# A change to a kernel

A Trainium2 kernel in raw Bass. Each change is traced through the code before it is run; then its result is given, and at the end why.

## The inputs

From the reference program:

~~~python
kernel_name = 'mk_xattn_ffn_d4_seqx_r8_81bec6'
~~~

The reference program's inputs, by name, type and shape:

~~~text
x: float32 [32, 128, 128]
ctx_1024: float32 [32, 128, 128]
fside_Bx16_0: float32 [32, 16]
mask_BxS2_if0: int32 [32, 128]
L0_xattn_w_q: float32 [128, 128]
L0_xattn_b_q: float32 [128]
L0_xattn_w_k: float32 [128, 128]
L0_xattn_b_k: float32 [128]
L0_xattn_w_v: float32 [128, 128]
L0_xattn_b_v: float32 [128]
L0_xattn_w_out: float32 [128, 128]
L0_xattn_b_out: float32 [128]
L0_ffn_w_freq_real: float32 [128, 128]
L0_ffn_w_freq_imag: float32 [128, 128]
L0_ffn_bias: float32 [128]
L1_xattn_Wk: float32 [128, 128]
L1_xattn_bk: float32 [128]
L1_xattn_Wv: float32 [128, 128]
L1_xattn_bv: float32 [128]
L1_xattn_Wq: float32 [128, 128]
L1_xattn_bq: float32 [128]
L1_xattn_Woff: float32 [80, 128]
L1_xattn_boff: float32 [80]
L1_xattn_Wo: float32 [128, 128]
L1_xattn_bo: float32 [128]
L1_ffn_gate_w: float32 [8, 128]
L1_ffn_w_up: float32 [8, 384, 128]
L1_ffn_w_down: float32 [8, 128, 192]
L1_ffn_sg_gate: float32 [192, 128]
L1_ffn_sg_up: float32 [192, 128]
L1_ffn_sg_down: float32 [128, 192]
L2_xattn_ln1_w: float32 [128]
L2_xattn_ln1_b: float32 [128]
L2_xattn_ln2_w: float32 [128]
L2_xattn_ln2_b: float32 [128]
L2_xattn_Wq: float32 [128, 1024]
L2_xattn_Wkv: float32 [128, 2048]
L2_xattn_Wout: float32 [1024, 128]
L2_ffn_router_w: float32 [128, 8]
L2_ffn_router_b: float32 [8]
L2_ffn_w1: float32 [8, 128, 1024]
L2_ffn_w2: float32 [8, 512, 128]
L3_xattn_Wq: float32 [128, 128]
L3_xattn_bq: float32 [128]
L3_xattn_Wk: float32 [128, 128]
L3_xattn_bk: float32 [128]
L3_ffn_gate_w: float32 [64, 128]
L3_ffn_gate_bias: float32 [64]
L3_ffn_Wg: float32 [64, 88, 128]
L3_ffn_Wu: float32 [64, 88, 128]
L3_ffn_Wd: float32 [64, 128, 88]
L3_ffn_Sg: float32 [176, 128]
L3_ffn_Su: float32 [176, 128]
L3_ffn_Sd: float32 [128, 176]
~~~

## The kernel

This version passes the check below. Parts that the changes do not touch are left out, as marked.

~~~python
from contextlib import ExitStack
import numpy as np
import concourse.bass as bass
from concourse import mybir
F32 = mybir.dt.float32
BF16 = mybir.dt.bfloat16
I32 = mybir.dt.int32
U16 = mybir.dt.uint16
U32 = mybir.dt.uint32
ALU = mybir.AluOpType
ACT = mybir.ActivationFunctionType
X = mybir.AxisListType.X
ds = bass.ds
P = 128
B = 32
GB = 4
G = B // GB
GT = GB * P
# ... lines 19 to 21 left out
H = 16
# ... lines 23 to 26 left out
    def __init__(self, sem, per, earlier=0):
        self.sem, self.per, self.credit = sem, per, per + 1 + earlier
    def at(self, g, n):
        return g * self.per + (self.credit + n)
# ... lines 31 to 39 left out
def run_sequences(eng, step, chain=None, links=0):
    c = lambda g: (Chain(eng, chain, g, links),) if chain else ()
    with eng.Fori(0, G - 1) as g:
        cs = c(g)
        for b in range(1, GB + 1):
            step(g, b, *cs)
    cs = c(G - 1)
    for b in range(1, GB):
        step(G - 1, b, *cs)
def more(g, b):
    return not isinstance(g, int) or g * GB + b < B
# ... lines 51 to 62 left out
    def take(self, n, dt=F32):
        words = n if dt == F32 else (n + 1) // 2
        assert self.used + words <= self.words, (self.used, words, self.words)
        at = self.words - self.used - words if self.from_end else self.used
        v = self.tensor[:, at:at + words]
        self.used += words
        return v if dt == F32 else v.bitcast(dt)
# ... lines 70 to 73 left out
        self.psum = ctx.enter_context(nc.psum_tensor("psum", [P, 8 * 512], F32))
        self.bank = [self.psum[:, i * 512:(i + 1) * 512] for i in range(8)]
# ... lines 76 to 89 left out
    def shared_counter(self, name, per, loops, credit=CREDIT):
        if name not in self.shared_sems:
            self.shared_sems[name] = [self.sem(name), 0]
            if credit:
                self.credits.append(Counter(self.shared_sems[name][0], credit - 1))
        entry = self.shared_sems[name]
        c = Counter(entry[0], per)
        c.credit = credit + entry[1]
        entry[1] += per * loops
        return c
def take_stats(core, b):
    return core.nc.vector.bn_stats(core.ln_stat[:, ds(b * 6, 6)], core.x[:, ds(b * P, P)]).then_inc(core.ln_sems[0], 1)
def layernorm(core, src, start, dst_t, t_scale=None, t_bias=None, taken=False, twice=False, buffers=None):
# ... lines 103 to 113 left out
    st = stat.rearrange("p (b s) -> p b s", s=6)
# ... lines 115 to 124 left out
    def dve_moments(v):
        v.wait_ge(stats_done, (n + 1) * B)
        nc.vector.tensor_tensor(mean, st[:, :, 1], st[:, :, 4], ALU.add).then_inc(chain, 1)
        nc.vector.tensor_tensor(delta, st[:, :, 1], st[:, :, 4], ALU.subtract).then_inc(chain, 1)
        nc.vector.tensor_tensor(dev, st[:, :, 2], st[:, :, 5], ALU.add).then_inc(chain, 1)
# ... lines 130 to 164 left out
    def act(a):
        with a.Fori(0, G) as g:
            for half in range(2):
                a.wait_ge(turned.sem, turned.at(g, half + 1))
                out = dst_t[:, ds(g * GT + half * 2 * P, 2 * P)]
                if t_scale is None:
                    ins = nc.scalar.activation(out, core.bank[half][:, 0:2 * P], ACT.Copy)
                else:
                    ins = nc.scalar.activation(out, core.bank[half][:, 0:2 * P], ACT.Identity,
                                               bias=t_bias, scale=t_scale)
                ins.then_inc(copied.sem, 1)
    return dict(dve=dve, dve_stats=dve_stats, dve_moments=dve_moments, dve_normalise=dve_normalise,
                pool=pool, pe=pe, act=act), (copied.sem, copied.at(G, 0))
def stage_attention0(core, arena, start):
    nc, d, bank = core.nc, core.dram, core.bank
    DH, QUADS = P // H, H // GB
    SCALE = 1.0 / DH ** 0.5
    xnT, ctxT, x = core.xnT, core.ctxT, core.x
# ... lines 183 to 189 stand in the diff
    vm = arena.take(GB * H * 40)
    ones = arena.take(P)
    nm = arena.take(2 * H)
    nm2 = [arena.take(P, BF16) for _ in range(2)]
    nmT = [arena.take(P, BF16) for _ in range(2)]
    pT = [arena.take(GT) for _ in range(2 * QUADS)]
    rsum = arena.take(P)
    aoT = arena.take(P)
    w_in = core.sem("a0_w_in")
# ... lines 199 to 205 stand in the diff
    mx = core.shared_counter("att_mx", GB * QUADS, G)
    nms = core.shared_counter("att_nms", GB, G)
    nmt = core.shared_counter("att_nmt", GB, G)
    nmc = core.shared_counter("att_nmc", GB, G)
    st = core.shared_counter("att_st", GB * QUADS, G)
    ex = core.shared_counter("att_ex", GB * QUADS, G)
    av = core.shared_counter("att_av", GB, G)
    aon = core.shared_counter("att_aon", GB, G)
# ... lines 214 to 216 left out
    def load(s):
        s.dma_start(w, d["a0_w"]).then_inc(w_in, 16)
        s.dma_start(bqk, d["a0_bqk"]).then_inc(w_in, 16)
        s.dma_start(core.bias_all, d["bias_rows"]).then_inc(w_in, 16)
        s.dma_start(core.bf16_all.bitcast(U16), d["consts_bf16"]).then_inc(w_in, 16)
        s.dma_start(ctxT[:, :], d["ctxT"]).then_inc(w_in, 16)
    def pool(p):
        nc.gpsimd.memset(vm, 0.0).then_inc(ones_set, 1)
        nc.gpsimd.memset(ones, 0.0).then_inc(ones_set, 1)
        p.wait_ge(ones_set, 2)
        for r in range(4):
# ... lines 228 to 246 stand in the diff
    def dve(v):
# ... lines 248 to 253 stand in the diff
            for t in range(QUADS):
                nc.vector.tensor_reduce(n[:, t * 4:t * 4 + 4], bank[t][:, :].rearrange("p (h k) -> p h k", h=4),
                                        X, ALU.max, negate=True).then_inc(mx.sem, 1)
        def split_max(g, b, c):
            n = nm[:, b % 2 * H:b % 2 * H + H]
            v.wait_ge(nmt.sem, nmt.at(g, b - 1))
            v.wait_ge(mx.sem, mx.at(g, (b + 1) * QUADS))
            parts = nm2[b % 2].rearrange("p (j s h) -> p j s h", s=2, h=H)
            every = n.unsqueeze(1).to_broadcast([P, 4, H])
            c.link(nc.vector.tensor_copy(parts[:, :, 0, :], every))
            nc.vector.tensor_tensor(parts[:, :, 1, :], every, parts[:, :, 0, :], ALU.subtract).then_inc(nms.sem, 1)
# ... lines 265 to 267 left out
            v.wait_ge(yd.sem, yd.at(g, b))
            nc.vector.tensor_tensor(aoT, bank[6][:, 0:P], rsum, ALU.mult).then_inc(aon.sem, 1)
        def update(g, b):
            v.wait_ge(yd.sem, yd.at(g, b + 1))
            xs = x[:, ds((g * GB + b) * P, P)]
            nc.vector.tensor_tensor(xs, xs, bank[6][:, 2 * P:3 * P], ALU.add).then_inc(xd.sem, 1)
        def stats(g, b):
            v.wait_ge(xd.sem, xd.at(g, b + 1))
            take_stats(core, g * GB + b)
# ... lines 277 to 289 stand in the diff
        step(0, 0, c)
        run_sequences(v, step, chain, c.n)
        normalise(G - 1, GB - 1, Chain(v, chain, G - 1, chain.per - 1))
        update(G - 1, GB - 1)
        stats(G - 1, GB - 1)
    def pe(t):
        fns["pe"](t)
        t.wait_ge(w_in, 80)
        t.wait_ge(ln_sem, ln_n)
        def rows(j):
# ... lines 300 to 306 stand in the diff
                    ins = nc.tensor.matmul(bank[j][:, r * P:(r + 1) * P], qm[b % GB][rows(j), r * P:(r + 1) * P],
                                           kT[rows(j), b % GB * P:(b % GB + 1) * P], start=True, stop=True)
                    if r == 3:
                        ins.then_inc(nat.sem, 1)
        def turn_max(g, b):
# ... lines 312 to 318 stand in the diff
            quads = (2 * pair, 2 * pair + 1)
            for q in quads:
                nc.tensor.matmul(bank[4 + q % 2], kT[rows(q), b % GB * P:(b % GB + 1) * P], qm[b % GB][rows(q), :],
                                 start=True, stop=False)
            for r in range(4):
                for q in quads:
                    h = q * 4 + r
                    ins = nc.tensor.matmul(bank[4 + q % 2][:, r * P:(r + 1) * P],
                                           core.sel_head[rows(q), h * P:(h + 1) * P], nmT[b % 2][rows(q), :],
                                           start=False, stop=r == 3)
                    if r == 3:
                        ins.then_inc(st.sem, 1)
        def weigh(g, b):
            t.wait_ge(ex.sem, ex.at(g, (b + 1) * QUADS))
            t.wait_ge(ones_set, 6)
            t.wait_ge(aon.sem, aon.at(g, b))
            t.wait_ge(xd.sem, xd.at(g, b))
            for part in range(2):
                for r in range(4):
                    for q in range(QUADS):
                        weights = ones[:, r * 32:(r + 1) * 32] if part else \
                            vm[:, (b % GB * QUADS + q) * 160 + r * 32:(b % GB * QUADS + q) * 160 + (r + 1) * 32]
                        ins = nc.tensor.matmul(bank[6][rows(q), part * P:(part + 1) * P], weights,
                                               pT[b % 2 * QUADS + q][:, r * P:(r + 1) * P], start=r == 0, stop=r == 3)
            ins.then_inc(av.sem, 1)
        def project_out(g, b):
            t.wait_ge(aon.sem, aon.at(g, b + 1))
            nc.tensor.matmul(bank[6][:, 2 * P:3 * P], aoT, wo, start=True, stop=False)
            nc.tensor.matmul(bank[6][:, 2 * P:3 * P], core.ones_row, core.bias["a0_out"], start=False, stop=True) \
# ... lines 348 to 354 stand in the diff
            t.wait_ge(ct.sem, ct.at(g, b + 1))
            nc.tensor.matmul(bank[7][:, 3 * P:4 * P], cT[:, b % GB * P:(b % GB + 1) * P], wv, start=True, stop=False)
            nc.tensor.matmul(bank[7][:, 3 * P:4 * P], core.ones_row, core.bias["a0_v"], start=False, stop=True) \
                .then_inc(proj.sem, 1)
# ... lines 359 to 381 stand in the diff
        fns["act"](a)
        a.wait_ge(w_in, 80)
        a.wait_ge(ones_set, 6)
        def copy_max(g, b):
            a.wait_ge(nmt.sem, nmt.at(g, b + 1))
            a.wait_ge(st.sem, st.at(g, (b - 1) * QUADS))
            nc.scalar.activation(nmT[b % 2], bank[7][:, 0:P // 2].bitcast(BF16), ACT.Copy).then_inc(nmc.sem, 1)
        def exps(g, b, pair):
            a.wait_ge(st.sem, st.at(g, b * QUADS + 2 * pair + 2))
            for q in (2 * pair, 2 * pair + 1):
                a.wait_ge(av.sem, av.at(g, b - 1))
                nc.scalar.activation(pT[b % 2 * QUADS + q], bank[4 + q % 2], ACT.Exp, scale=SCALE).then_inc(ex.sem, 1)
        def copy_qkv(g, b):
# ... lines 395 to 403 stand in the diff
            nc.scalar.activation(out, bank[7][:, 3 * P:4 * P].rearrange("p (h e) -> p h e", h=H), ACT.Copy).then_inc(qkv.sem, 1)
        def step(g, b):
            exps(g, b, 0)
            copy_qkv(g, b + 2)
            exps(g, b, 1)
            if more(g, b + 1):
                copy_max(g, b + 1)
        copy_qkv(0, 0)
# ... lines 412 to 414 left out
        run_sequences(a, step)
    return dict(load=load, pool=pool, dve=dve, pe=pe, act=act), [(xd.sem, xd.at(G, 0))]
def stage_fourier_ffn(core, arena, start):
    nc, d, bank = core.nc, core.dram, core.bank
# ... lines 419 to 423 left out
    xT = arena.take(GT)
    fns, ln_done = layernorm(core, x, start, dst_t=xnT, taken=True)
    w_in = core.sem("f0_w_in")
# ... lines 427 to 432 left out
    def pool(p):
        fns["pool"](p)
        p.wait_ge(*ln_done)
        with p.Fori(0, G) as g:
            for half in range(2):
                p.wait_ge(yd.sem, yd.at(g, half - 1))
                nc.gpsimd.tensor_copy(xT[:, half * 2 * P:(half + 1) * 2 * P],
                                      xnT[:, ds(g * GT + half * 2 * P, 2 * P)]).then_inc(ct.sem, 1)
    def pe(t):
# ... lines 442 to 451 left out
        with t.Fori(0, G) as g:
            for half in range(2):
                t.wait_ge(ct.sem, ct.at(g, half + 1))
                t.wait_ge(xd.sem, xd.at(g, half - 1))
                for b in range(2):
                    out = bank[2 + half][:, b * P:(b + 1) * P]
                    nc.tensor.matmul(out, xT[:, (half * 2 + b) * P:(half * 2 + b + 1) * P], m, start=True, stop=False)
                    ins = nc.tensor.matmul(out, core.ones_row, core.bias["ffn0"], start=False, stop=True)
# ... lines 460 to 466 left out
    def dve(v):
        fns["dve"](v)
        with v.Fori(0, G) as g:
            for half in range(2):
                v.wait_ge(yd.sem, yd.at(g, half + 1))
                xs = x[:, ds(g * GT + half * 2 * P, 2 * P)]
# ... lines 473 to 477 left out
def run_lagged(step, eng, chain=None, links=0):
    c = lambda g: (Chain(eng, chain, g, links),) if chain else ()
    with eng.Fori(0, G - 2) as g:
        cs = c(g)
        for b in range(2, GB + 2):
            step(g, b, *cs)
        assert not chain or cs[0].n == links + chain.per, (cs[0].n, links, chain.per)
    cs = c(G - 2)
    for b in range(2, 2 * GB + 2):
        step(G - 2, b, *cs)
def stage_attention1(core, arena, start):
    nc, d, bank = core.nc, core.dram, core.bank
    x, xnT, ctxT = core.x, core.xnT, core.ctxT
    NK, DH = 5, P // H
# ... lines 492 to 504 left out
    qpT, qn = arena.take(GT), arena.take(GT)
    cT = arena.take(GT)
# ... lines 507 to 510 left out
    kvs = [arena.take(3 * GT, BF16) for _ in range(2)]
# ... lines 512 to 521 left out
    w_in, set_, pre = core.sem("a1_w_in"), core.sem("a1_set"), core.sem("a1_pre")
# ... lines 523 to 569 left out
    def pool(p):
        for sem, n in start:
# ... lines 572 to 583 left out
        def split_kv(g, b):
            p.wait_ge(kvd.sem, kvd.at(g, b + 1))
            k4 = parts(b)
            nc.gpsimd.tensor_tensor(k4[:, 1, 0], kvr, ones[:, 0:1].to_broadcast([P, 2 * P]), ALU.mult).then_inc(kvl.sem, 1)
            p.wait_ge(kvl.sem, kvl.at(g, 2 * b + 1))
            nc.gpsimd.tensor_tensor(k4[:, 2, 0], kvr, k4[:, 1, 0], ALU.subtract).then_inc(kvl.sem, 1)
        def step(g, b):
            if more(g, b + 2):
                turn_in(g, b + 2)
            if more(g, b + 1):
                split_kv(g, b + 1)
# ... lines 595 to 599 left out
        run_lagged(step, p)
# ... lines 601 to 607 left out
    def pe(t):
# ... lines 609 to 615 left out
        def project_q(g, b):
            nc.tensor.matmul(bank[6], wq, xnT[:, ds((g * GB + b) * P, GT)], start=True, stop=True).then_inc(qpj.sem, 1)
        def offsets(g, b):
            t.wait_ge(qpc.sem, qpc.at(g, b // GB + 1))
            for i in range(GB):
                out = bank[6][:, i * R:(i + 1) * R]
                nc.tensor.matmul(out, qpT[:, i * P:(i + 1) * P], woff, start=True, stop=False)
                ins = nc.tensor.matmul(out, core.ones_row, core.bias["a1_off"], start=False, stop=True)
# ... lines 624 to 629 left out
        def project_kv(g, b):
# ... lines 631 to 633 left out
            nc.tensor.matmul(out, core.ones_row, core.bias["a1_kv"], start=False, stop=True).then_inc(kvp.sem, 1)
# ... lines 635 to 671 left out
        def project_out(g, b):
            t.wait_ge(cxc.sem, cxc.at(g, b + 1))
            nc.tensor.matmul(bank[7][:, P:2 * P], cxT, wo, start=True, stop=False)
            nc.tensor.matmul(bank[7][:, P:2 * P], core.ones_row, core.bias["a1_out"], start=False, stop=True) \
                .then_inc(yd.sem, 1)
        def step(g, b):
            if not more(g, b):
                t.wait_ge(xd.sem, xd.at(g, b - 2))
                turn_ctx(g, b - 2)
                project_out(g, b - 2)
                return
            for m in range(OCTS):
                n = b * OCTS + m
                if more(g, (n + 2) // OCTS):
                    places(g, n + 2)
                sample(g, n)
                if m == 1 and more(g, b + 1):
                    t.wait_ge(offr.sem, offr.at(g, (b + 2) // GB + 1) if more(g, b + 2) else offr.at(G, 0))
                    t.wait_ge(qnc.sem, qnc.at(g, (b + 1) // 2 + 1))
                    project_kv(g, b + 1)
                if m == 1 and b >= 2:
                    turn_ctx(g, b - 2)
                if m == 3 and b >= 2:
                    project_out(g, b - 2)
                if m == 4 and b % GB == 1 and more(g, b + 3):
                    t.wait_ge(kvd.sem, kvd.at(g, b + 2))
                    project_q(g, b + 3)
                if m == 4 and b % 2 == 0 and more(g, b + 2):
                    t.wait_ge(kvd.sem, kvd.at(g, b + 2))
                    turn_q(g, b + 2)
                if m == 5 and more(g, b + 1):
                    t.wait_ge(xd.sem, xd.at(g, b - 1))
                    turn_rows(g, b + 1)
                if m == 6 and b % GB == 1 and more(g, b + 3):
                    offsets(g, b + 3)
# ... lines 707 to 717 left out
        run_lagged(step, t)
    def act(a):
# ... lines 720 to 722 left out
        def copy_q(g, b):
            a.wait_ge(qpj.sem, qpj.at(g, b // GB + 1))
            nc.scalar.activation(qpT, bank[6], ACT.Identity, bias=bq).then_inc(qpc.sem, 1)
# ... lines 726 to 756 left out
        def step(g, b):
            if not more(g, b):
                if more(g, b - 1):
                    copy_values(g, b - 1, NK - 1)
                    exps(g, b - 1)
                copy_ctx(g, b - 2)
                return
            for m in range(OCTS):
                if m not in DVE_OCTS:
                    onehot(g, b * OCTS + m)
                if m == 1 and b:
                    copy_values(g, b - 1, NK - 1)
                if m == 3 and b >= 2:
                    copy_ctx(g, b - 2)
                if m == 3 and b:
                    exps(g, b - 1)
                if m in (3, 5, 7, 9):
                    copy_values(g, b, (m - 3) // 2)
                if m == 4 and more(g, b + 1):
                    high_part(g, b + 1)
                if m == 6 and b % GB == 1 and more(g, b + 3):
                    copy_q(g, b + 3)
                if m == 6 and b % 2 == 0 and more(g, b + 2):
                    copy_qn(g, b + 2)
                if m == 7 and more(g, b + 1):
                    copy_rows(g, b + 1)
# ... lines 783 to 788 left out
        run_lagged(step, a)
    def dve(v):
# ... lines 791 to 804 left out
        def spread(row, g, b):
            return row[:, ds(g * GB + b, GB)].unsqueeze(2).to_broadcast([P, GB, R])
        def wrap_turns(g, b, c):
            v.wait_ge(off.sem, off.at(g, b // GB + 1))
            nc.vector.tensor_tensor(v3(t_), v3(bank[6][:, 0:GB * R]),
                                    ref.unsqueeze(1).to_broadcast([P, GB, R]), ALU.add).then_inc(offr.sem, 1)
            v.wait_ge(offr.sem, offr.at(g, b // GB + 1))
            c.link(nc.vector.tensor_tensor(t_, t_, token.to_broadcast([P, GB * R]), ALU.add))
# ... lines 813 to 849 left out
        def key_products(g, b, k):
# ... lines 851 to 856 left out
            nc.vector.tensor_tensor(prod[:, k * 2 * P:(k + 1) * 2 * P].rearrange("p (i h e) -> p i h e", i=2, h=H), g4,
                                    q4.unsqueeze(1).to_broadcast([P, 2, H, DH]), ALU.mult).then_inc(kp.sem, 1)
        def scores(g, b, ch):
# ... lines 860 to 867 left out
            nc.vector.tensor_tensor(s3, s3, mxs.unsqueeze(1).to_broadcast([P, NK, H]), ALU.subtract) \
                .then_inc(scd.sem, 1)
        def weights(g, b, ch):
# ... lines 871 to 873 left out
            ch.link(nc.vector.scalar_tensor_tensor(by_head(pw), by_head(ee), 0.5,
                                                   sm.unsqueeze(1).to_broadcast([P, NK, H]), ALU.mult, ALU.mult))
            at = b % GB * 2 * R
            nc.vector.tensor_tensor(aw.rearrange("p (k i h) -> p k i h", i=2, h=H),
                                    w01[:, at:at + 2 * R].rearrange("p (k i h) -> p k i h", i=2, h=H),
                                    by_head(pw).unsqueeze(2).to_broadcast([P, NK, 2, H]), ALU.mult) \
                .then_inc(awd.sem, 1)
        def weigh_values(g, b):
            v.wait_ge(awd.sem, awd.at(g, b + 1))
            v.wait_ge(gc.sem, gc.at(g, (b + 1) * NK))
            nc.vector.tensor_tensor(pv.rearrange("p (r e) -> p r e", e=DH),
                                    gv[b % 2].rearrange("p (r e) -> p r e", e=DH),
                                    aw.unsqueeze(2).to_broadcast([P, 2 * R, DH]), ALU.mult).then_inc(vpd.sem, 1)
# ... lines 887 to 895 left out
        def step(g, b, c):
            if b and more(g, b - 1):
                key_products(g, b - 1, NK - 1)
                scores(g, b - 1, c)
            if not more(g, b):
                if more(g, b - 1):
                    weights(g, b - 1, c)
                    weigh_values(g, b - 1)
                update(g, b - 2)
                if more(g, b - 1):
                    sum_values(g, b - 1)
                return
            key_products(g, b, 0)
            if more(g, b + 1):
                rest_part(g, b + 1)
            if b:
                weights(g, b - 1, c)
            for m in DVE_OCTS[0:1]:
                onehot(g, b * OCTS + m)
            if b >= 2:
                update(g, b - 2)
            if b % GB == 3 and more(g, b + 1):
                place_rows(g, b + 1, c)
            key_products(g, b, 1)
            if b:
                weigh_values(g, b - 1)
            if b % GB == 2 and more(g, b + 2):
                wrap_rest(g, b + 2, c)
            key_products(g, b, 2)
            if b:
                sum_values(g, b - 1)
            for m in DVE_OCTS[1:2]:
                onehot(g, b * OCTS + m)
            if b % GB == 2 and more(g, b + 2):
                wrap_last(g, b + 2, c)
            key_products(g, b, 3)
            if b % GB == 0:
                cell_weights(g, b, c)
            if b % GB == 1 and more(g, b + 3):
                wrap_turns(g, b + 3, c)
            if b % GB == 2 and more(g, b + 2):
                cells(g, b + 2, c)
# ... lines 938 to 946 left out
        run_lagged(step, v, chain, c.n)
    return dict(load=load, sp=sp, pool=pool, dve=dve, pe=pe, act=act), [(xd.sem, xd.at(G, 0))]
def stage_attention2(core, arena, start):
    nc, d, bank = core.nc, core.dram, core.bank
    x, xnT = core.x, core.xnT
    DH = 64
    TILES = H * DH // P
# ... lines 954 to 959 left out
    qT = arena.take(TILES * GT)
    kT = arena.take(TILES * GT)
    cT = arena.take(GT)
# ... lines 963 to 965 left out
    pT = [[arena.take(GT) for _ in range(2)] for _ in range(2)]
# ... lines 967 to 969 left out
    def columns(t, b):
        return slice(t * GT + b % GB * P, t * GT + (b % GB + 1) * P)
    def heads(b, half, part):
        at = b % 2 * H + half * 8 + part * 4
        return slice(at, at + 4)
    def probs_of(b, half, part):
        at = (half * 2 + part) * GT
        return probs[b % 2][:, at:at + GT]
    w_in, ctx_in, gain_set = (core.sem(f"a2_{n}") for n in ("w_in", "ctx_in", "gain_set"))
    ln_x, x_done = layernorm(core, x, start, dst_t=xnT, t_scale=lnp[:, 2:3], t_bias=lnp[:, 3:4], taken=True, twice=True)
    ln_ctx, ctx_done = layernorm(core, nat_buf, [(ctx_in, 16), (w_in, 48)] + start, dst_t=cnT,
                                 t_scale=lnp[:, 0:1], t_bias=lnp[:, 1:2],
                                 buffers=(qT[:, 0:6 * B], qT[:, 6 * B:10 * B], qT[:, 10 * B:11 * B]))
# ... lines 983 to 986 left out
    vc = core.shared_counter("att_qkv", 2 * GB, G)
# ... lines 988 to 1004 left out
    def pool(p):
# ... lines 1006 to 1011 left out
        def normalise(g, b, half):
            p.wait_ge(inv.sem, inv.at(g, 2 * b + half + 1))
            rows3 = probs[b % 2][:, half * 2 * GT:(half + 1) * 2 * GT].rearrange("p (h k) -> p h k", k=P)
            at = b % 2 * H + half * 8
            nc.gpsimd.tensor_tensor(rows3, rows3, share[:, at:at + 8].unsqueeze(2).to_broadcast([P, 8, P]),
                                    ALU.mult).then_inc(norm.sem, 1)
        def step(g, b):
            normalise(g, b, 1)
            if more(g, b + 2):
                turn_in(g, b + 2)
            if more(g, b + 1):
                normalise(g, b + 1, 0)
# ... lines 1024 to 1027 left out
        run_sequences(p, step)
    def dve(v):
# ... lines 1030 to 1039 left out
        def scale_q(g, b, half):
            v.wait_ge(pj.sem, pj.at(g, 4 * b + (Q1 if half else Q0) + 1))
            for i in range(4):
                t = half * 4 + i
                col = (g * GB + b) * TILES + t
                at = t * GT + b % GB * P
                ins = nc.vector.tensor_scalar(qT[:, at:at + P], proj_bank[0][:, i * P:(i + 1) * P], gain[:, ds(col, 1)],
# ... lines 1047 to 1067 left out
        def step(g, b):
            if more(g, b + 1):
                row_max(g, b + 1, 0)
            invert(g, b, 1)
            copy_turned(g, b, 0)
            if more(g, b + 2):
                scale_q(g, b + 2, 0)
            if b:
                update(g, b - 1)
            if more(g, b + 1):
                invert(g, b + 1, 0)
            copy_turned(g, b, 1)
            if more(g, b + 1):
                row_max(g, b + 1, 1)
            if more(g, b + 2):
                scale_q(g, b + 2, 1)
# ... lines 1084 to 1091 left out
        run_sequences(v, step)
        update(G - 1, GB - 1)
    def pe(t):
# ... lines 1095 to 1099 left out
        def natural(g, b, half):
# ... lines 1101 to 1103 left out
            for i in range(4):
                at = columns(half * 4 + i, b)
                for part in range(2):
                    ins = nc.tensor.matmul(nat_bank[part][:, i * P:(i + 1) * P], qT[rows(part), at], kT[rows(part), at],
# ... lines 1108 to 1132 left out
        def project_v(g, b, half, queries):
# ... lines 1134 to 1138 left out
            nc.tensor.matmul(proj_bank[half], cT[:, b % GB * P:(b % GB + 1) * P], wv[:, half * GT:(half + 1) * GT],
                             start=True, stop=True).then_inc(vp.sem, 1)
        def weigh(g, b, half):
            t.wait_ge(pc.sem, pc.at(g, 4 * b + 2 * half + 2))
            t.wait_ge(vc.sem, vc.at(g, 2 * b + 2))
            t.wait_ge(aon.sem, aon.at(g, 2 * b + half))
            for i in range(4):
                for part in range(2):
                    at = b % GB * H * DH + (2 * (half * 4 + i) + part) * DH
                    ins = nc.tensor.matmul(bank[4][rows(part), i * P:(i + 1) * P], v_rows[:, at:at + DH],
                                           pT[half][part][:, i * P:(i + 1) * P], start=True, stop=True)
            ins.then_inc(av.sem, 1)
        def project_out(g, b):
            t.wait_ge(aon.sem, aon.at(g, 2 * b + 2))
            t.wait_ge(xd.sem, xd.at(g, b))
            for k in range(TILES):
                ins = nc.tensor.matmul(bank[7][:, 0:P], aoT[:, k * P:(k + 1) * P], wo[:, k * P:(k + 1) * P],
                                       start=k == 0, stop=k == TILES - 1)
            ins.then_inc(yd.sem, 1)
        def step(g, b):
            if more(g, b + 1):
                natural(g, b + 1, 0)
            turn(g, b, 0)
            if b:
                project_out(g, b - 1)
            if more(g, b + 2):
                project(g, b + 2, Q0, b + 1)
                project(g, b + 2, K0, b + 1)
            weigh(g, b, 0)
            turn(g, b, 1)
            if more(g, b + 1):
                natural(g, b + 1, 1)
            if more(g, b + 2):
                project(g, b + 2, Q1, b + 1)
                project(g, b + 2, K1, b + 1)
            weigh(g, b, 1)
            if more(g, b + 1):
                for half in range(2):
                    project_v(g, b + 1, half, b + 3 if more(g, b + 2) else 0)
# ... lines 1178 to 1186 left out
        run_sequences(t, step)
        project_out(G - 1, GB - 1)
    def act(a):
# ... lines 1190 to 1192 left out
        def copy_k(g, b, half):
            a.wait_ge(pj.sem, pj.at(g, 4 * b + (K1 if half else K0) + 1))
            out = kT.rearrange("p (t b k) -> p t b k", b=GB, k=P)[:, half * 4:half * 4 + 4, b % GB, :]
            nc.scalar.activation(out, proj_bank[1].rearrange("p (t k) -> p t k", k=P), ACT.Copy).then_inc(kc.sem, 1)
        def copy_v(g, b, half):
            a.wait_ge(vp.sem, vp.at(g, 2 * b + half + 1))
            at = b % GB * H * DH + half * GT
            nc.scalar.activation(v_rows[:, at:at + GT], proj_bank[half], ACT.Copy).then_inc(vc.sem, 1)
        def exps(g, b, half):
            a.wait_ge(mx.sem, mx.at(g, 2 * b + half + 1))
            a.wait_ge(tp.sem, tp.at(g, 4 * (b - 2) + 2 * half + 2))
            for part in range(2):
                cols = heads(b, half, part)
                for i in range(4):
                    ins = nc.scalar.activation(probs_of(b, half, part)[:, i * P:(i + 1) * P],
                                               nat_bank[part][:, i * P:(i + 1) * P], ACT.Exp,
                                               bias=nm[:, cols.start + i:cols.start + i + 1],
                                               accum_out=total[:, cols.start + i:cols.start + i + 1])
            ins.then_inc(ex.sem, 1)
        def copy_out(g, b, half):
            a.wait_ge(av.sem, av.at(g, 2 * b + half + 1))
            a.wait_ge(yd.sem, yd.at(g, b))
            nc.scalar.activation(aoT[:, half * GT:(half + 1) * GT], bank[4], ACT.Copy).then_inc(aon.sem, 1)
        def step(g, b):
            if b:
                copy_out(g, b - 1, 1)
            if more(g, b + 1):
                exps(g, b + 1, 0)
            if more(g, b + 2):
                copy_k(g, b + 2, 0)
            copy_out(g, b, 0)
            if more(g, b + 1):
                exps(g, b + 1, 1)
            if more(g, b + 2):
                copy_k(g, b + 2, 1)
            if more(g, b + 1):
                copy_v(g, b + 1, 0)
                copy_v(g, b + 1, 1)
# ... lines 1231 to 1239 left out
        run_sequences(a, step)
        copy_out(G - 1, GB - 1, 1)
    return dict(load=load, pool=pool, dve=dve, pe=pe, act=act), [(xd.sem, xd.at(G, 0))]
def attention3(core, arena, start):
    nc, d, bank = core.nc, core.dram, core.bank
    x, xnT, ctxT = core.x, core.xnT, core.ctxT
    C1 = P + 1
    w, bqk = arena.take(2 * P), arena.take(2)
    ctxa = arena.take(B * C1)
    qT, kT, pT = arena.take(GT), arena.take(GT), arena.take(GT)
# ... lines 1250 to 1252 left out
    w_in, set_ = core.sem("a3_w_in"), core.sem("a3_set")
# ... lines 1254 to 1258 left out
    nmc = core.shared_counter("att_nmc", 1, G)
    st = core.shared_counter("att_st", 1, G)
# ... lines 1261 to 1264 left out
    def load(s):
        s.dma_start(w, d["a3_w"]).then_inc(w_in, 16)
        s.dma_start(bqk, d["a3_bqk"]).then_inc(w_in, 16)
# ... lines 1268 to 1270 left out
        for sem, n in start:
# ... lines 1272 to 1280 left out
    def pe_scores(t, g):
        t.wait_ge(pc.sem, pc.at(g, 0))
        nc.tensor.matmul(bank[0], w[:, 0:P], xnT[:, ds(g * GT, GT)], start=True, stop=True).then_inc(pj.sem, 1)
        nc.tensor.matmul(bank[1], w[:, P:2 * P], ctxT[:, ds(g * GT, GT)], start=True, stop=True) \
# ... lines 1285 to 1287 left out
        for b in range(GB):
            cols = slice(b * P, (b + 1) * P)
            ins = nc.tensor.matmul(bank[2][:, cols], qT[:, cols], kT[:, cols], start=True, stop=True)
        ins.then_inc(nat.sem, 1)
    def pe_values(t, g):
# ... lines 1293 to 1297 left out
        t.wait_ge(nmc.sem, nmc.at(g, 1))
        for b in range(GB):
            cols = slice(b * P, (b + 1) * P)
            nc.tensor.matmul(bank[4][:, cols], kT[:, cols], qT[:, cols], start=True, stop=False)
            ins = nc.tensor.matmul(bank[4][:, cols], core.sel_head[:, 0:P], nmT[:, cols], start=False, stop=True)
        ins.then_inc(st.sem, 1)
# ... lines 1304 to 1314 left out
    def act_scores(a, g):
        a.wait_ge(st.sem, st.at(g, 0))
        for i, dst in enumerate((qT, kT)):
            a.wait_ge(pj.sem, pj.at(g, i + 1))
            nc.scalar.activation(dst, bank[i], ACT.Identity, bias=bqk[:, i:i + 1]).then_inc(pc.sem, 1)
    def act_values(a, g):
        a.wait_ge(nmt.sem, nmt.at(g, 1))
        nc.scalar.activation(nmT, bank[3].bitcast(BF16)[:, 0:GT], ACT.Copy).then_inc(nmc.sem, 1)
        a.wait_ge(st.sem, st.at(g, 1))
# ... lines 1324 to 1349 left out
class Router:
    def __init__(self, core, arena, tag, experts, links, steps, group):
        self.group = group
        self.core, self.e, self.steps = core, experts, steps
# ... lines 1354 to 1367 left out
    def largest(self, c, sel, values, threshold, k, e):
        nc = self.core.nc
        v3 = lambda a: a[:, 0:self.group * e].rearrange("p (b e) -> p b e", e=e)
        thr = threshold.unsqueeze(2).to_broadcast([P, self.group, e])
# ... lines 1372 to 1378 left out
        c.link(nc.vector.tensor_tensor(v3(self.cum), v3(self.cum), left.unsqueeze(2).to_broadcast([P, self.group, e]),
# ... lines 1380 to 1382 left out
class Top2Softmax(Router):
# ... lines 1384 to 1386 left out
    def dve(self, v, g, psum):
# ... lines 1388 to 1400 left out
        bc = lambda a: a.unsqueeze(2).to_broadcast([P, self.group, 8])
# ... lines 1402 to 1413 left out
class Top1Softmax(Router):
# ... lines 1415 to 1417 left out
    def dve(self, v, g, psum):
# ... lines 1419 to 1421 left out
        bc = lambda a: a.unsqueeze(2).to_broadcast([P, self.group, 8])
# ... lines 1423 to 1439 left out
class GroupedTop8(Router):
    def __init__(self, core, arena, tag, group):
        super().__init__(core, arena, tag, 64, 24, 1, group)
        self.bias, self.reset8 = arena.take(64), arena.take(self.group * 8)
        self.groups = arena.take(self.group * 8 * 2)
        self.mask = self.eq
    def dve(self, v, g, psum):
# ... lines 1447 to 1452 left out
        c.link(nc.vector.tensor_tensor(v3(choice), v3(score), self.bias.unsqueeze(1).to_broadcast([P, self.group, 64]),
# ... lines 1454 to 1465 left out
        c.link(nc.vector.tensor_tensor(v8(masked), v8(choice), gsel.unsqueeze(2).to_broadcast([P, self.group * 8, 8]),
# ... lines 1467 to 1478 left out
        c.link(nc.vector.tensor_tensor(v3(sel), v3(sel), total.unsqueeze(2).to_broadcast([P, self.group, 64]), ALU.mult))
# ... lines 1480 to 1485 left out
def stage_experts(tag, make_router, experts, top_k, shared, width, rows, quads, router_bias=None, before=None, group=GB):
    TILES = -(-(B * P * top_k + experts * (P - 1)) // P)
    TILES = -(-TILES // (4 * quads)) * 4 * quads
    tiles = width // rows
    PER = 4 // tiles
    S = 4 // PER
# ... lines 1492 to 1501 left out
    def stage(core, arena, start):
        nc, d, bank = core.nc, core.dram, core.bank
# ... lines 1504 to 1521 left out
        scratch = arena.take(n_bufs * GT)
        bufs = [scratch[:, i * GT:(i + 1) * GT] for i in range(n_bufs)]
# ... lines 1524 to 1547 left out
        w_in, experts_in = core.sem(f"{tag}_w_in"), core.sem(f"{tag}_experts_in")
# ... lines 1549 to 1594 left out
        slots = [xnT[:, i * GT:(i + 1) * GT] for i in range(8)]
# ... lines 1596 to 1607 left out
        def load(s):
# ... lines 1609 to 1616 left out
            if own_scores:
                s.dma_start(router.bias, d[f"{tag}_bias"]).then_inc(w_in, 16)
# ... lines 1619 to 1708 left out
        def pe(t):
# ... lines 1710 to 1712 left out
            def shared_part(g, u):
                for k in range(2):
# ... lines 1715 to 1717 left out
                    nc.tensor.matmul(bank[u % 2 * 2 + k][0:rows, :], up[:, col:col + rows],
                                     xnT[:, ds(g * GT, GT)], start=True, stop=True).then_inc(ud.sem, 1)
# ... lines 1720 to 1730 left out
            def rank(g):
                t.wait_ge(rt.sem, rt.at(g, 1))
                nc.tensor.matmul(bank[7][:, 0:N], core.earlier_b, chosen, start=True, stop=False, skip_group_check=True)
                for b in range(group):
                    later = group - b
                    ins = nc.tensor.matmul(
                        bank[7][:, (b + 1) * experts:N + experts].rearrange("p (n e) -> p n e", e=experts), core.ones_b,
                        chosen[:, b * experts:(b + 1) * experts].unsqueeze(1).to_broadcast([P, later, experts]),
                        start=False, stop=b == group - 1, skip_group_check=True)
                ins.then_inc(rk.sem, 1)
            def score(g):
# ... lines 1742 to 1747 left out
                for b in range(group):
                    out = logits[:, b * experts:(b + 1) * experts]
                    ins = nc.tensor.matmul(out, xT[:, b * P:(b + 1) * P], gate_w, start=True, stop=router_bias is None)
                    if router_bias:
                        ins = nc.tensor.matmul(out, core.ones_row, core.bias[router_bias], start=False, stop=True)
# ... lines 1753 to 1833 left out
            def step(g, u, first=False, last=False):
                if not (last and u == UNITS - 1):
                    up_products(g, u + 1)
                if u % S == 0 and not (last and u // S + AHEAD >= quads):
                    turn_x(g, u // S + AHEAD)
                turn_hidden(g, u)
                if not first:
                    down_products(g, u - 1)
# ... lines 1842 to 1848 left out
        def act(a):
# ... lines 1850 to 1862 left out
            def stage_rows(g, first_of_all=False):
                for i in range(2):
# ... lines 1865 to 1867 left out
                    nc.scalar.activation(
                        staged[i].rearrange("p (b k d) -> p b k d", b=HALF, k=top_k)[:, :, :, 0:P],
                        xn[:, i * HALF * P:(i + 1) * HALF * P].rearrange("p (b d) -> p b d", d=P).unsqueeze(2)
                        .to_broadcast([P, HALF, top_k, P]), ACT.Copy).then_inc(xl[i].sem, 1)
# ... lines 1872 to 1910 left out
            def step(g, u, first=False, last=False):
                if not (last and u == UNITS - 1):
                    silu(g, u + 1)
                if u % S == 0 and not (last and u // S + AHEAD >= quads):
                    copy_x(g, u // S + AHEAD)
                if not first and u % S == 0:
                    weigh_y(g, u // S - 1)
# ... lines 1918 to 1933 left out
        def dve(v):
# ... lines 1935 to 1940 left out
            st = stat.rearrange("p (b s) -> p b s", s=6)
            def spread(g):
# ... lines 1943 to 1950 left out
                nc.vector.tensor_tensor(mean, st[:, :, 1], st[:, :, 4], ALU.add)
                nc.vector.tensor_tensor(delta, st[:, :, 1], st[:, :, 4], ALU.subtract)
                c.link(nc.vector.tensor_tensor(dev, st[:, :, 2], st[:, :, 5], ALU.add))
# ... lines 1954 to 1973 left out
            def add_shared(g, e):
                v.wait_ge(yd.sem, yd.at(g, e + 1))
                v.wait_ge(xd.sem, xd.at(g, e))
                xs_ = x[:, ds(g * GT, GT)]
# ... lines 1978 to 1982 left out
            def rank(g):
                c = Chain(v, ranks, g)
                v.wait_ge(rk.sem, rk.at(g, 1))
                c.link(nc.vector.tensor_tensor(be(key), be(bank[7][:, 0:N]),
                                               carry.unsqueeze(1).to_broadcast([P, group, experts]), ALU.add))
# ... lines 1988 to 1996 left out
                for b in range(group):
                    ins = nc.vector.tensor_tensor(
                        found4[:, b], key[:, b * experts:(b + 1) * experts].unsqueeze(1).to_broadcast(pairs[:1] + pairs[2:]),
                        best3[:, b, :].unsqueeze(2).to_broadcast(pairs[:1] + pairs[2:]), ALU.is_equal)
                c.link(ins)
                for b in range(group):
                    ins = nc.vector.tensor_tensor(
                        found4[:, b], found4[:, b],
                        router.comb[:, b * experts:(b + 1) * experts].unsqueeze(1).to_broadcast(pairs[:1] + pairs[2:]),
# ... lines 2006 to 2046 left out
            over_cols = lambda a_: a_.unsqueeze(1).to_broadcast(shape)
            ended, here = (router.scratch[:, i * COLS * experts:(i + 1) * COLS * experts]
                           .rearrange("p (c e) -> p c e", e=experts) for i in range(2))
            ids = tile_id[:, 0:COLS].unsqueeze(2).to_broadcast(shape)
# ... lines 2051 to 2086 left out
            def step(g, u, first=False, last=False):
                v.wait_ge(ht.sem, ht.at(g, u + 1))
                v.wait_ge(dn.sem, dn.at(g, u - 1))
                nc.vector.tensor_copy(hTs[u % 2][0:rows], bank[6 + u % 2][0:rows, :]).then_inc(hc.sem, 1)
                if not (last and u == UNITS - 1):
                    hidden(g, u + 1)
                if u % S == S - 1 and not (last and u // S + AHEAD >= quads):
                    tags(g, u // S + AHEAD)
# ... lines 2095 to 2119 left out
BIAS_ROWS = {"a0_v": P, "a0_out": P, "ffn0": P, "a1_kv": 2 * P, "a1_off": 80, "a1_out": P, "router2": 8}
CONSTS = {"ident": P, "ones_row": P, "ones_row_cut": P, "head_mask": H, "neg_half": B,
          "dft_cos": P, "dft_sin": P, "dft_msin": P}
def build(nc, d, out, last_stage):
    with ExitStack() as ctx:
        core = Core(nc, ctx, d)
        core.x = core.sb("x", B * P)
        core.ctxT = core.sb("ctxT", B * P)
        core.xnT = core.sb("xnT", B * P)
        core.ln_stat, core.ln_moments = core.sb("ln_stat", 6 * B)[:, :], core.sb("ln_moments", 4 * B)[:, :]
        core.ln_rstd, core.ln_xn = core.sb("ln_rstd", B)[:, :], core.sb("ln_xn", GT)
        consts = core.sb("consts", sum(CONSTS.values()))
        at = 0
# ... lines 2133 to 2135 left out
        core.held = core.sem("held")
        core.ident, core.ones_row = core.const["ident"], core.const["ones_row"]
        core.head_mask, core.neg_half = core.const["head_mask"], core.const["neg_half"]
        bias = core.sb("bias_rows", sum(BIAS_ROWS.values()))
        core.bias, at = {}, 0
        for name, n in BIAS_ROWS.items():
            core.bias[name] = bias[:, at:at + n]
            at += n
        cb = core.sb("consts_bf16", 3 * P + H * P, BF16)
        core.bias_all, core.bf16_all = bias[:, :], cb[:, :]
        core.ident_b, core.sel_head = cb[:, 0:P], cb[:, P:P + H * P]
        core.earlier_b, core.ones_b = cb[:, P + H * P:2 * P + H * P], cb[:, 2 * P + H * P:3 * P + H * P]
# ... lines 2148 to 2158 left out
        def _(s):
# ... lines 2160 to 2164 left out
            for i, st in enumerate(stages):
# ... lines 2166 to 2169 left out
                if "sp" in st:
                    st["sp"](s)
# ... lines 2172 to 2176 left out
        def _(t):
            for st in stages:
                st["pe"](t)
        @block.scalar
        def _(a):
            for st in stages:
                st["act"](a)
        @block.vector
        def _(v):
            for st in stages:
                st["dve"](v)
        @block.gpsimd
        def _(p):
            for st in stages:
                st["pool"](p)
# ... lines 2192 to 2210 left out
    earlier = (k[:, None] < k[None, :]).astype(np.float32)
# ... lines 2212 to 2297 left out
~~~

## The check

Each version is built for the chip and then run in the instruction-level simulator with its race detector on. The run must end, and the outputs must be finite and agree with the reference within bounds. A version can fail by a data race, a semaphore race, a deadlock, NaN or inf, wrong values, a read of memory that it has not written, or a refusal by the build. The simulator fills memory that was never written with NaN and refuses most reads of bytes that still belong to an earlier tile.

## Change 1, to the kernel above

~~~diff
--- before.py
+++ after.py
@@ -183,7 +183,7 @@
     w = arena.take(4 * P)
     wq, wk, wv, wo = (w[:, i * P:(i + 1) * P] for i in range(4))
     bqk = arena.take(2)
-    qT, kT = arena.take(GT), arena.take(GT)
+    kT = arena.take(GT)
     qm = [arena.take(GT) for _ in range(GB)]
     row_mask = arena.take(4)
     cT = arena.take(GB * P)
@@ -199,7 +199,7 @@
     ones_set, masks_set = core.sem("a0_ones_set"), core.sem("a0_masks_set")
     fns, (ln_sem, ln_n) = layernorm(core, x, start, dst_t=xnT)
     proj = core.shared_counter("att_proj", GB, G)
-    qkv = core.shared_counter("att_qkv", 3 * GB, G)
+    qkv = core.shared_counter("att_qkv", 2 * GB, G)
     ct = core.shared_counter("att_ct", GB, G)
     qm_p = core.shared_counter("att_qm_p", GB, G)
     nat = core.shared_counter("att_nat", GB * QUADS, G)
@@ -228,19 +228,12 @@
             nc.gpsimd.memset(ones[:, r * 40:r * 40 + DH], 1.0).then_inc(ones_set, 1)
         fns["pool"](p)
         p.wait_ge(w_in, 80)
-        p.wait_ge(masks_set, 1)
         def prepare(g, b):
             if not more(g, b):
                 return
             p.wait_ge(proj.sem, proj.at(g, b - GB + 1))
             nc.gpsimd.tensor_copy(cT[:, b % GB * P:(b % GB + 1) * P], ctxT[:, ds((g * GB + b) * P, P)]) \
                 .then_inc(ct.sem, 1)
-            p.wait_ge(qkv.sem, qkv.at(g, 3 * b + 1))
-            p.wait_ge(st.sem, st.at(g, (b - GB + 1) * QUADS))
-            nc.gpsimd.tensor_tensor(
-                qm[b % GB].rearrange("p (r q) -> p r q", r=4),
-                qT[:, b % GB * P:(b % GB + 1) * P].unsqueeze(1).to_broadcast([P, 4, P]),
-                row_mask.unsqueeze(2).to_broadcast([P, 4, P]), ALU.mult).then_inc(qm_p.sem, 1)
         with p.Fori(0, G) as g:
             for b in range(GB):
                 prepare(g, b)
@@ -248,6 +241,12 @@
         fns["dve"](v)
         nc.vector.tensor_reduce(row_mask, core.head_mask.rearrange("p (j r) -> p r j", r=4), X, ALU.add) \
             .then_inc(masks_set, 1)
+        def mask_queries(g, b):
+            v.wait_ge(proj.sem, proj.at(g, b + 1))
+            v.wait_ge(st.sem, st.at(g, (b - GB + 1) * QUADS))
+            nc.vector.scalar_tensor_tensor(
+                qm[b % GB].rearrange("p (r q) -> p r q", r=4), bank[7][:, P:2 * P].unsqueeze(1).to_broadcast([P, 4, P]),
+                bqk[:, 0:1], row_mask.unsqueeze(2).to_broadcast([P, 4, P]), ALU.add, ALU.mult).then_inc(qm_p.sem, 1)
         def row_max(g, b):
             n = nm[:, b % 2 * H:b % 2 * H + H]
             v.wait_ge(nat.sem, nat.at(g, (b + 1) * QUADS))
@@ -277,13 +276,18 @@
         def step(g, b, c):
             if more(g, b + 1):
                 row_max(g, b + 1)
+            if more(g, b + 1):
+                split_max(g, b + 1, c)
+            if more(g, b + 2):
+                mask_queries(g, b + 2)
             if b:
                 normalise(g, b - 1, c)
-            if more(g, b + 1):
-                split_max(g, b + 1, c)
-            if b:
                 update(g, b - 1)
                 stats(g, b - 1)
+        v.wait_ge(w_in, 80)
+        v.wait_ge(masks_set, 1)
+        mask_queries(0, 0)
+        mask_queries(0, 1)
         c = Chain(v, chain, 0)
         row_max(0, 0)
         split_max(0, 0, c)
@@ -300,7 +304,7 @@
             return slice(j * 32, (j + 1) * 32)
         def natural(g, b):
             t.wait_ge(qm_p.sem, qm_p.at(g, b + 1))
-            t.wait_ge(qkv.sem, qkv.at(g, 3 * b + 3))
+            t.wait_ge(qkv.sem, qkv.at(g, 2 * b + 2))
             t.wait_ge(mx.sem, mx.at(g, b * QUADS))
             for r in range(4):
                 for j in range(QUADS):
@@ -312,7 +316,8 @@
             t.wait_ge(nms.sem, nms.at(g, b + 1))
             t.wait_ge(nmc.sem, nmc.at(g, b))
             if more(g, b + 1):
-                t.wait_ge(qkv.sem, qkv.at(g, 3 * (b + 2)))
+                t.wait_ge(qkv.sem, qkv.at(g, 2 * (b + 2)))
+                t.wait_ge(qm_p.sem, qm_p.at(g, b + 2))
             nc.tensor.transpose(bank[7][:, 0:P // 2].bitcast(BF16), nm2[b % 2], core.ident_b).then_inc(nmt.sem, 1)
         def turned_scores(g, b, pair):
             t.wait_ge(ex.sem, ex.at(g, b * QUADS + pair * 2))
@@ -348,7 +353,8 @@
                 .then_inc(yd.sem, 1)
         def project(g, b):
             t.wait_ge(nmc.sem, nmc.at(g, b - 1))
-            t.wait_ge(qkv.sem, qkv.at(g, 3 * b))
+            t.wait_ge(qkv.sem, qkv.at(g, 2 * b))
+            t.wait_ge(qm_p.sem, qm_p.at(g, b))
             at = ds((g * GB + b) * P, P)
             nc.tensor.matmul(bank[7][:, P:2 * P], wq, xnT[:, at], start=True, stop=True)
             nc.tensor.matmul(bank[7][:, 2 * P:3 * P], wk, ctxT[:, at], start=True, stop=True)
@@ -359,23 +365,25 @@
         def step(g, b):
             t.wait_ge(nmc.sem, nmc.at(g, b + 1))
             turned_scores(g, b, 0)
+            if b >= 2:
+                project_out(g, b - 2)
             if more(g, b + 1):
                 natural(g, b + 1)
-            if b:
-                weigh(g, b - 1)
             if more(g, b + 2):
                 project(g, b + 2)
             turned_scores(g, b, 1)
+            if b:
+                weigh(g, b - 1)
             if more(g, b + 1):
                 turn_max(g, b + 1)
-            if b:
-                project_out(g, b - 1)
         project(0, 0)
         project(0, 1)
         natural(0, 0)
         turn_max(0, 0)
         step(0, 0)
-        run_sequences(t, step)
+        step(0, 1)
+        run_lagged(step, t)
+        project_out(G - 1, GB - 2)
         weigh(G - 1, GB - 1)
         project_out(G - 1, GB - 1)
     def act(a):
@@ -395,9 +403,8 @@
             if not more(g, b):
                 return
             a.wait_ge(proj.sem, proj.at(g, b + 1))
-            a.wait_ge(qm_p.sem, qm_p.at(g, b - GB + 1))
+            a.wait_ge(st.sem, st.at(g, (b - GB + 1) * QUADS))
             slot = slice(b % GB * P, (b % GB + 1) * P)
-            nc.scalar.activation(qT[:, slot], bank[7][:, P:2 * P], ACT.Identity, bias=bqk[:, 0:1]).then_inc(qkv.sem, 1)
             nc.scalar.activation(kT[:, slot], bank[7][:, 2 * P:3 * P], ACT.Identity, bias=bqk[:, 1:2]) \
                 .then_inc(qkv.sem, 1)
             out = vm[:, b % GB * H * 40:(b % GB + 1) * H * 40].rearrange("p (h n) -> p h n", n=40)[:, :, 0:DH]
~~~

### Trace

1. The hunks, in order.
   - Arena: `qT` goes and `kT` stays, so GT words are freed.
   - `att_qkv` drops from 3*GB to 2*GB per group.
   - Pool: the `masks_set` wait and the product into `qm` go; `cT` copies stay.
   - DVE: new `mask_queries` reads bank 7 columns P:2P, `bqk` and `row_mask`, writes `qm`, and increments `qm_p`.
   - DVE `step`: order becomes row_max, split_max, mask_queries, normalise, update, stats, with two warm-up masks before it.
   - PE: `natural`, `turn_max` and `project` get new `qkv` thresholds, and `turn_max` and `project` new `qm_p` waits.
   - PE `step`: `project_out` lags by two, `weigh` follows the second score pair, and `run_lagged` replaces `run_sequences`.
   - ACT: `copy_qkv` loses the q copy and waits on `st`.

2. The `qkv` counts. ACT now increments for k and v only, twice a sequence. `natural(b)` waits 2b+2 (k and v of b), `project(b)` waits 2b (b-1 copied), and `turn_max(b)` waits 2(b+2) when b+1 exists. For b=0 these are 2, 0 and 4. With 32 sequences the total is 64 = 8*G, matching `2 * GB` per group. The counts agree.

3. Is the new DVE operand set legal and written? `scalar_tensor_tensor` takes bank 7 (PSUM), `row_mask` (SBUF) and the pointer scalar `bqk[:, 0:1]`. Only one tensor input lies in PSUM, as the Trainium skill's PSUM page demands. All start at partition 0. `bqk` lands under `w_in` and DVE waits `v.wait_ge(w_in, 80)`. `row_mask` is written by DVE's `tensor_reduce` with `masks_set`, and DVE waits `v.wait_ge(masks_set, 1)` before the first mask. Closed. The arithmetic (q + bias) * mask equals the old activation followed by the product.

4. Reuse of `qm[b % GB]`. `mask_queries(4)` waits `st.at(g, (b - GB + 1) * QUADS)`, which is 4 for b=4: all `turned_scores` of sequence 0. Those matmuls follow `natural(0)` on PE, and the PSUM page states that matmuls complete in program order, so both readers are finished. `kT` has the same wait in `copy_qkv`. Closed.

5. Bank 7. `project(b)` waits `qkv` 2b and `qm_p` b, so both readers of b-1 have finished before the next write. `turn_max(b)` waits `qm_p.at(g, b + 2)` and `qkv` 2(b+2), so the transpose does not meet the readers of b+1. Remaining question: DVE's mask and ACT's k copy both wait `proj.at(g, b + 1)` and may read bank 7 together. The Trainium skill's PSUM page says two engines reading one bank and quadrant at once collide, reads against reads included. No printed line orders these two reads, so on the chip this is a hazard from the first sequence. The printed text does not settle whether the simulator's detector counts two reads as a fault. It stays open.

6. Bank 6. `weigh(b-1)` waits `aon` b-1 and `xd` b-1, so `update(b-2)` has read columns 2P:3P before `weigh` writes. `project_out(b-1)` waits `aon` b, which follows the last DVE read of the weighted sums. `update` waits `yd`. Closed by `t.wait_ge(xd.sem, xd.at(g, b))` and the `aon` wait.

7. Does DVE's earlier `update` stall against the lagged `project_out`? DVE step b ends in `update(b-1)` and `stats(b-1)`, the first needing `yd` b, from `project_out(b-1)` in PE step b+1. To get there, PE needs `nmc` b+2: `copy_max(b+1)` follows `turn_max(b+1)` in PE step b, whose inputs `split_max(b+1)` and `mask_queries(b+2)` now come before `normalise` in DVE step b. `turned_scores(b+1, 0)` needs the exps of b, which ACT does before `copy_max(b+1)`. `project_out(b-1)` needs `aon` b, from `normalise(b-1)`, already issued by DVE. For b=1: PE step 1 does `weigh(0)` and `turn_max(2)`, DVE normalises 0 and stops on `yd` 1, PE step 2 issues `project_out(0)`. The same holds at a middle trip such as b=10. No cycle.

8. Start. `project(0, 1)` waits `qm_p` 1 and `qkv` 2; DVE's `mask_queries(0, 0)` and ACT's `copy_qkv(0, 0)` need only `proj` 1. Then `mask_queries(0, 1)` sees `proj` 2. `natural(0, 0)` follows. PE `step(0, 0)` and `step(0, 1)` cover sequences 0 and 1. Closed.

9. The DVE chain. Step 0 links only one split; other middle steps link one split and one normalise, and step 31 one normalise. The totals per step are unchanged by the new order, and the last group ends on 2+2+2+1 = 7 = per-1, if `normalise` has one link; its body is partly left out.

10. The PE loop end, with G=8, GB=4, B=32. `run_lagged` runs `eng.Fori(0, G - 2)`, g=0..5, with `range(2, GB + 2)`, b=2..5: sequences 2..25. Its tail is `for b in range(2, 2 * GB + 2): step(G - 2, b, *cs)`, so g=6 and b=2..9: sequences 26..33. Sequences 32 and 33 do not exist. Does PE's `step` drop them? Attention1's steps open with `if not more(g, b):` and return. The new attention0 step is printed whole, and it opens with `t.wait_ge(nmc.sem, nmc.at(g, b + 1))` followed at once by `turned_scores(g, b, 0)`. It has no such test.

11. The value awaited. For g=6, b=8 the wait is `nmc.at(6, 9)`, that is 6*4 + 9 = 33 copies past the credit. ACT makes one copy per sequence, `copy_max(b+1)` only under `more(g, b + 1)`, so it ends at 32; nor can `turn_max` feed a 33rd, since PE step 31 has `more` false and skips it.

12. Can a later stage supply increment 33? `att_nmc` is shared with attention1 and attention2, whose increments come from DVE, stopped as step 13 shows, and with attention3, whose `act_values` first waits `nmt`, which PE must produce. PE streams run stage by stage (`for st in stages: st["pe"](t)`), so PE stands at step 32 and never reaches that stage. ACT may move on to later code but finds no PE results there.

13. Other engines at that point. DVE finishes step 31 only once `yd` reaches 31, from `project_out(30)`. In PE order that call lies after the wait of step 32, so DVE stops in `update(G - 1, 30 - 28)` with `yd` at 30. `project_out(G - 1, GB - 2)` after the loop is never reached. PE and DVE are both stuck, on every schedule.

14. Build. The surplus steps index `kT`, `qm` and `pT` modulo GB or 2, `more` blocks `project` and `natural`, and no chain is passed to `run_lagged`, so its assertion is vacuous. Nothing printed refuses the build.

15. Weighing. The certain fault is PE's wait for a 33rd `nmc` copy in the surplus step 32. The unordered pair of reads of bank 7 (step 5) comes earlier, but whether the check counts it is open, so it ranks second. The forecast is that the kernel runs through sequence 31's scores and then hangs.

Verdict before the run: it deadlocks (chance of passing: 3 in 100).

### Result

The version failed with a data race.

~~~text
PsumBankConflict: PSUM bank conflict (core 0): DVE READ(psum) and the earlier Activation READ(psum) both use PSUM bank 7, partitions 0-31, and nothing orders them: the earlier instruction is Activation instruction #17 and engine DVE is only synchronized with Activation instructions through #16.
Prior Instruction I-16471 : ACT Activation wait:S[att_st]>=117 out=[dt.float32@scratch_set+514:[[35840, 128], [1, 128]]] in=[dt.float32@psum_set+3840:[[4096, 128], [1, 128]], dt.float32@scratch_set+513:[[35840, 128], [1, 1]], 1, 0] func=ActivationFunctionType.Identity  update:S[att_qkv]++1
Current Instruction I-19392 : DVE TensorScalarPtr wait:S[att_st]>=117 out=[dt.float32@scratch_set+1026:[[35840, 128], [1, 512]]] in=[dt.float32@psum_set+3712:[[4096, 128], [0, 4], [1, 128]], dt.float32@scratch_set+512:[[35840, 128], [1, 1]], dt.float32@scratch_set+3074:[[35840, 128], [1, 4], [0, 128]]] op0=AluOpType.add reverse0=False op1=AluOpType.mult reverse1=False apply_transpose=False is_tensor_scalar_addr=False is_scalar_tensor_tensor=True is_tensor_tensor_scan=False negate_second_output=False  update:S[att_qm_p]++1
~~~

## Trying a fix

Step 5 found this: Activation #17, the k copy at bank 7 offset 3840, against DVE's mask at 3712. One added wait must order them, on ACT since DVE needs only `proj` and `st`. Steps 10 to 13 found a hidden hang; a guard in PE's `step` mends it.

~~~diff
--- before.py
+++ after.py
@@ -364,4 +364,6 @@
                 .then_inc(proj.sem, 1)
         def step(g, b):
+            if not more(g, b):
+                return
             t.wait_ge(nmc.sem, nmc.at(g, b + 1))
             turned_scores(g, b, 0)
@@ -405,4 +407,5 @@
             a.wait_ge(proj.sem, proj.at(g, b + 1))
             a.wait_ge(st.sem, st.at(g, (b - GB + 1) * QUADS))
+            a.wait_ge(qm_p.sem, qm_p.at(g, b + 1))
             slot = slice(b % GB * P, (b % GB + 1) * P)
             nc.scalar.activation(kT[:, slot], bank[7][:, 2 * P:3 * P], ACT.Identity, bias=bqk[:, 1:2]) \
~~~

ACT now reads q's bank only after `mask_queries(b)`, and `turn_max` already separates masks from `copy_max`. The mask of b+2 needs `natural(b+1)` and `project(b+2)`, neither of which needs that copy, so no cycle appears. The guard drops sequences 32 and 33, leaving `project_out` of 30 and 31 to the tail. No counts or space change. The main remaining risk is a fault in left-out lines or another one hidden by this race. Chance of passing: 88 in 100.

The patched version passed the check.

The run confirms that the two edits together pass; no chip ran the patched version, and the guard was never run without the wait. The `qm_p` wait cures the race. It rules out the overlap of the mask with the k and v copies of the same sequence, which the bank rule forbids anyway. The wait did not have to stand on ACT: that `mask_queries` waits only for `proj` and `st` is no reason against a wait in it for both `qkv` counts of the same sequence, which would order the same reads. DVE's mask and the lag of `project_out` stay.

## Why change 1 failed

The deciding rule is in the message and on the Trainium skill's PSUM page: two engines must be ordered per bank and quadrant, even for reads of disjoint columns. Before the change ACT alone copied q, k and v, in its own order. An overlap on a chip raises `PSUM_COLLISION` and mostly returns wrong data, so the harm is real. For the hang the rule is that a wait for more increments than are ever made never ends.

The trace in hindsight. Step 5 left open whether two reads count as a fault, and step 15 put this "second", although it comes at sequence 0 and the hang at step 32. The PSUM page it cited has "reads against reads included", and the check lists a data race. That rule and the identical waits sufficed to rank it first, since the checker needs only a missing order, not an actual overlap.

The hang of steps 10 to 13 follows from the printed code but was not run by itself, because the race stopped the run earlier. The patched version lacks it: `if not more(g, b):` now returns before the `nmc` wait.

Step 9's "7 = per-1" rests on a chain constant that is not printed; of the link counts only the single link of `split_max` can be read, since the body of `normalise` is partly left out, as the step says. Step 10 overstates attention1: only its PE and ACT steps open with `if not more(g, b):`, its DVE step makes that test later, and its Pool step opens with `if more(g, b + 2):`. The finding about attention0's PE step does not depend on this.

To carry over. When a change puts accesses to one PSUM bank and 32-partition quadrant on two engines, reads included, check that semaphore waits order them; one producer count awaited by two readers leaves a read-against-read bank conflict. Rank such a conflict by when it is first met.
